# A change to a kernel

A Trainium2 kernel in raw Bass. Each change is traced through the code before it is run; then its result is given, and at the end why.

## The inputs

From the reference program:

~~~python
kernel_name = 'mk_dlrm_tower_d1_rec_r8_26dd7d'
~~~

The reference program's inputs, by name, type and shape:

~~~text
r_dense_features: float32 [512, 128]
ids: int32 [512, 26]
tbl_0: float32 [1250, 128]
tbl_1: float32 [1250, 128]
tbl_2: float32 [12500, 128]
tbl_3: float32 [1000, 128]
tbl_4: float32 [1000, 128]
tbl_5: float32 [1250, 128]
tbl_6: float32 [125000, 128]
tbl_7: float32 [1250, 128]
tbl_8: float32 [1000, 128]
tbl_9: float32 [1250, 128]
tbl_10: float32 [1000, 128]
tbl_11: float32 [1000, 128]
tbl_12: float32 [1250, 128]
tbl_13: float32 [12500, 128]
tbl_14: float32 [1000, 128]
tbl_15: float32 [1250, 128]
tbl_16: float32 [12500, 128]
tbl_17: float32 [1000, 128]
tbl_18: float32 [12500, 128]
tbl_19: float32 [1000, 128]
tbl_20: float32 [1000, 128]
tbl_21: float32 [12500, 128]
tbl_22: float32 [12500, 128]
tbl_23: float32 [12500, 128]
tbl_24: float32 [1000, 128]
tbl_25: float32 [1000, 128]
W_top1: float32 [607, 512]
b_top1: float32 [512]
W_top2: float32 [512, 256]
b_top2: float32 [256]
W_top3: float32 [256, 1]
~~~

## The kernel

This version passes the check below.

~~~python
from contextlib import ExitStack
import numpy as np
import concourse.bass as bass
from concourse import mybir
ALU = mybir.AluOpType
ACT = mybir.ActivationFunctionType
F32 = mybir.dt.float32
F32R = mybir.dt.float32r
BF16 = mybir.dt.bfloat16
I32 = mybir.dt.int32
P = 128
B = 512
D = 128
F = 26
N = F + 1
NPAD = 32
TILES = B // P
BANK = 512
H1, H2 = 512, 256
M1, M2 = H1 // P, H2 // P
ONEHOT_TABLES = [4, 10, 11, 19, 20, 24, 25, 3, 8, 14]
LOOKUP_FROM = [0] * 8 + [P, 2 * P]
V = 1000
CH = 8
CH_V = CH - 1
VP = V // CH
VP_A = VP // 16 * 16
NOH = len(ONEHOT_TABLES)
WHOLE = LOOKUP_FROM.count(0)
TABLE_RING = 4
WORK_RING = 2
ROWS_RING = 3
def is_gathered(f, t):
    return f not in ONEHOT_TABLES or t * P < LOOKUP_FROM[ONEHOT_TABLES.index(f)]
GATHERED = [f for f in range(F) if is_gathered(f, 0)]
SOURCES = [[f + 1 for f in GATHERED if is_gathered(f, t)] for t in range(TILES)]
GROUPS = [(t, s[i:i + 4]) for t, s in enumerate(SOURCES) for i in range(0, len(s), 4)]
GROUPS[-1:] = [(TILES - 1, GROUPS[-1][1][:-1]), (TILES - 1, GROUPS[-1][1][-1:])]
AFTER_LOOKUP = [[], [0], [1], [2], [3], [4], [5], [6, 7], [8], [9, 10]]
IN_MIDDLE = [[11], [14], [16]]
AT_END = [[12, 13], [15], [17, 18]]
ORDER = sum(AFTER_LOOKUP, [])
for _t in range(TILES - 1):
    ORDER += IN_MIDDLE[_t] + AT_END[_t]
assert ORDER == list(range(len(GROUPS)))
GROUPS_UP_TO = [sum(t <= tile for t, _ in GROUPS) for tile in range(TILES)]
WARM_UP = 14
HIGH, LOW = PARTS = range(2)
TRI = 3
TRIANGLE = []
_at = 0
for _i in range(0, N, TRI):
    TRIANGLE.append((_i, N - 1 - _i, _at))
    _at += TRI * (N - 1 - _i)
ZC = -(-_at // P)
ZUSED = _at
FIRST_COPIES = sum(at < P for _, _, at in TRIANGLE)
FIRST_ROWS = FIRST_COPIES * TRI
BY_VECTOR = len(TRIANGLE) - 2
def runs(features):
    out = []
    for slot, n in enumerate(features):
        if out and out[-1][1] + out[-1][2] == n:
            out[-1][2] += 1
        else:
            out.append([slot, n, 1])
    return out
def weight_rows():
    first_row = [D + sum(N - 1 - a for a in range(i)) for i in range(N)]
    out = []
    for i, length, at in TRIANGLE:
        for u in range(TRI):
            row, z, left = first_row[i + u], at + u * length, N - 1 - (i + u)
            if out and out[-1][0] + out[-1][2] == row and out[-1][1] + out[-1][2] == z:
                out[-1][2] += left
            elif left > 0:
                out.append([row, z, left])
    cut = []
    for row, z, left in out:
        while left:
            k = min(left, P - z % P)
            cut.append((row, z, k))
            row, z, left = row + k, z + k, left - k
    return cut
def build(nc, dense_by_column, ids, ids_by_table, tables, w1, b1, w2, b2, w3, identity, table_rows, out):
    with ExitStack() as ctx:
        def sb(name, shape, dt):
            return ctx.enter_context(nc.sbuf_tensor(name, shape, dt))
        def sem(name):
            return ctx.enter_context(nc.semaphore(name))
        ident_sb = sb("ident_sb", [P, P], F32)
        row_id = sb("row_id", [P, CH], F32)
        minus_row_id = sb("minus_row_id", [P, 1], F32)
        distance = sb("distance", [VP, B], F32)
        ident = ident_sb[:, :]
        zeros = sb("zeros", [P, BANK], BF16)
        ids_sb = sb("ids_sb", [P, TILES, F], I32)
        dense_sb = sb("dense_sb", [D, B], F32)
        rows_sb = sb("rows_sb", [P, ROWS_RING, len(GATHERED), D], F32)
        xt = sb("xt", [P, B, N], F32)
        table_sb = sb("table_sb", [VP, TABLE_RING, CH * D], F32)
        parts_sb = [sb(f"part{i}_sb", [VP, WORK_RING, CH * D], F32R) for i in PARTS]
        idrow = sb("idrow", [P, TABLE_RING, B], I32)
        onehot = sb("onehot", [VP, WORK_RING, CH, B], F32R)
        zz = sb("zz", [P, N + 1, NPAD], F32)
        z = sb("z", [P, ZC * P], F32)
        zt = sb("zt", [P, 2, ZC, P], F32)
        h1 = sb("h1", [P, 2, M1, P], F32)
        h2 = sb("h2", [P, TILES, M2, P], F32)
        w1z = sb("w1z", [P, ZC, H1], F32)
        w1d = sb("w1d", [P, 3, H1], F32)
        w2_sb = sb("w2_sb", [P, M1, H2], F32)
        w3_sb = sb("w3_sb", [P, M2], F32)
        b1_sb = sb("b1_sb", [P, M1], F32)
        b2_sb = sb("b2_sb", [P, M2], F32)
        y_sb = sb("y_sb", [P, P], F32)
        def bank(name, banks=1):
            return ctx.enter_context(nc.psum_tensor(name, [P, banks, BANK], F32))
        ps_a = bank("ps_a", 2)
        ps_rows = bank("ps_rows", 2)
        ps_gram = bank("ps_gram", 2)
        ps_z = bank("ps_z")
        ps_h2 = bank("ps_h2")
        SPB = NPAD // 2
        ids_landed = sem("ids_landed")
        ident_landed = sem("ident_landed")
        row_id_landed = sem("row_id_landed")
        dense_landed = sem("dense_landed")
        w1d_landed = sem("w1d_landed")
        w1z_landed = sem("w1z_landed")
        layers_landed = sem("layers_landed")
        idrow_landed = [sem(f"idrow_landed{i}") for i in range(TABLE_RING)]
        table_landed = [sem(f"table_landed{i}") for i in range(TABLE_RING)]
        group_landed = [sem(f"group_landed{g}") for g in range(len(GROUPS))]
        zeros_ready = sem("zeros_ready")
        w1z_zeroed = sem("w1z_zeroed")
        gram_zeroed = sem("gram_zeroed")
        w1d_summed = sem("w1d_summed")
        onehot_ready = sem("onehot_ready")
        last_onehot_ready = sem("last_onehot_ready")
        dense_copied = sem("dense_copied")
        row_id_negated = sem("row_id_negated")
        distance_ready = sem("distance_ready")
        part_ready = [sem(f"part{i}_ready") for i in PARTS]
        lookup_done = sem("lookup_done")
        lookup_copied = sem("lookup_copied")
        group_turned = sem("group_turned")
        group_copied = sem("group_copied")
        gram_done = sem("gram_done")
        blocks_turned = sem("blocks_turned")
        first_chunk_packed = sem("first_chunk_packed")
        triangle_packed = sem("triangle_packed")
        z_turned = sem("z_turned")
        z_copied = sem("z_copied")
        h1_done = sem("h1_done")
        h1_low_ready = sem("h1_low_ready")
        h1_high_ready = sem("h1_high_ready")
        h2_done = sem("h2_done")
        h2_ready = sem("h2_ready")
        y_done = sem("y_done")
        y_copied = sem("y_copied")
        stored = sem("stored")
        def diagonal(i, length):
            flat, step = zz[:, :, :].rearrange("p m n -> p (m n)"), NPAD + 1
            first = i * step + 1
            return flat[:, first:first + TRI * step].rearrange("p (r l) -> p r l", r=TRI)[:, :, 0:length]
        def z_bank(t, c):
            return ps_rows[:, 0, :] if t == TILES - 1 and c == 0 else ps_z[:, 0, :]
        def h2_block(t, m):
            return ps_rows[:, 1, 0:P] if t == TILES - 1 and m == M2 - 1 else ps_h2[:, 0, m * P:(m + 1) * P]
        def y_row(t):
            return ps_h2[NPAD * t:NPAD * t + 1, 0, H2:H2 + P]
        W1Z = weight_rows()
        block = ctx.enter_context(nc.Block())
        @block.sync
        def _(sp):
            def load_table(h):
                s, f = h % TABLE_RING, ONEHOT_TABLES[h]
                if h >= TABLE_RING:
                    sp.wait_ge(lookup_done, h - TABLE_RING + 1)
                sp.dma_start(idrow[:, s, :], ids_by_table[f:f + 1, :].to_broadcast([P, B])).then_inc(idrow_landed[s], 16)
                rows = tables[f].rearrange("(p c) d -> p (c d)", c=CH)
                sp.dma_start(table_sb[0:VP_A, s, :], rows[0:VP_A, :]).then_inc(table_landed[s], 16)
                sp.dma_start(table_sb[VP_A:VP, s, :], rows[VP_A:VP, :]).then_inc(table_landed[s], 16)
            sp.dma_start(ids_sb[:, :, :], ids.rearrange("(t p) f -> p t f", p=P)).then_inc(ids_landed, 16)
            sp.dma_start(row_id[:, :], table_rows).then_inc(row_id_landed, 16)
            load_table(0)
            sp.dma_start(ident_sb[:, :], identity).then_inc(ident_landed, 16)
            sp.dma_start(dense_sb[:, :], dense_by_column).then_inc(dense_landed, 16)
            for h in range(1, TABLE_RING):
                load_table(h)
            sp.wait_ge(w1z_zeroed, 1)
            per_table = -(-len(W1Z) // (NOH - TABLE_RING))
            for h in range(TABLE_RING, NOH):
                load_table(h)
                if h == TABLE_RING:
                    sp.dma_start(w1d[:, 0, :], w1[0:D, :]).then_inc(w1d_landed, 16)
                    sp.dma_start(w1d[:, 1, :], w1[w1.shape[0] - D:, :]).then_inc(w1d_landed, 16)
                first = (h - TABLE_RING) * per_table
                for row, at, count in W1Z[first:first + per_table]:
                    sp.dma_start(w1z[at % P:at % P + count, at // P, :], w1[row:row + count, :]).then_inc(w1z_landed, 16)
            sp.dma_start(w2_sb[:, :, :], w2.rearrange("(m p) n -> p m n", p=P)).then_inc(layers_landed, 16)
            with nc.allow_non_contiguous_dma(reason="biases and the last layer's weights: a value per partition"):
                sp.dma_start(w3_sb[:, :], w3.rearrange("(m p) o -> p (m o)", p=P)).then_inc(layers_landed, 16)
                sp.dma_start(b1_sb[:, :], b1.rearrange("(m p) -> p m", p=P)).then_inc(layers_landed, 16)
                sp.dma_start(b2_sb[:, :], b2.rearrange("(m p) -> p m", p=P)).then_inc(layers_landed, 16)
            sp.wait_ge(y_copied, TILES)
            sp.dma_start(out.rearrange("(t p) o -> t (o p)", p=P), y_sb[0:P:NPAD, :]).then_inc(stored, 16)
            sp.wait_ge(stored, 16)
        @block.gpsimd
        def _(pool):
            pool.wait_ge(ids_landed, 16)
            for g, (t, features) in enumerate(GROUPS):
                if t >= ROWS_RING and t != GROUPS[g - 1][0]:
                    pool.wait_ge(group_turned, GROUPS_UP_TO[t - ROWS_RING])
                for n in features:
                    f = n - 1
                    pool.indirect_dma_start(
                        rows_sb[:, t % ROWS_RING, GATHERED.index(f), :], None, tables[f],
                        bass.IndirectOffsetOnAxis(ids_sb[:, t, f:f + 1], 0),
                    ).then_inc(group_landed[g], 16)
        @block.tensor
        def _(pe):
            def lookup(h):
                w, lo = h % WORK_RING, LOOKUP_FROM[h]
                if h >= 2:
                    pe.wait_ge(lookup_copied, h - 1)
                for part in PARTS:
                    pe.wait_ge(part_ready[part], h + 1)
                    for c in range(CH):
                        if part == HIGH and c < CH_V:
                            pe.wait_ge(onehot_ready, CH_V * h + c + 1)
                        elif part == HIGH:
                            pe.wait_ge(last_onehot_ready, h + 1)
                        last = pe.matmul(ps_a[:, h % 2, lo:], parts_sb[part][:, w, c * D:(c + 1) * D],
                                         onehot[:, w, c, lo:], start=(part == HIGH and c == 0),
                                         stop=(part == LOW and c == CH - 1))
                last.then_inc(lookup_done, 1)
            def turn_group(g):
                t, features = GROUPS[g]
                if g >= 2:
                    pe.wait_ge(group_copied, g - 1)
                if g == 0:
                    pe.wait_ge(ident_landed, 16)
                pe.wait_ge(group_landed[g], 16 * len(features))
                for slot, n in enumerate(features):
                    last = pe.transpose(ps_rows[:, g % 2, slot * P:(slot + 1) * P],
                                        rows_sb[:, t % ROWS_RING, GATHERED.index(n - 1), :], ident)
                last.then_inc(group_turned, 1)
            def gram(t, half):
                if half == 0:
                    pe.wait_ge(group_copied, GROUPS_UP_TO[t])
                    pe.wait_ge(lookup_copied, sum(lo < (t + 1) * P for lo in LOOKUP_FROM))
                    if t == 0:
                        pe.wait_ge(dense_copied, 1)
                        pe.wait_ge(gram_zeroed, 1)
                    else:
                        pe.wait_ge(blocks_turned, t)
                for s in range(SPB):
                    for j in range(P // NPAD):
                        x = xt[:, t * P + j * NPAD + half * SPB + s, :]
                        last = pe.matmul(ps_gram[j * NPAD:j * NPAD + N, half, s * N:(s + 1) * N], x, x,
                                         start=True, stop=True)
                if half == 1:
                    last.then_inc(gram_done, 1)
            def turn_z(t, chunks):
                if t < TILES - 1:
                    pe.wait_ge(triangle_packed, t + 1)
                elif 0 in chunks:
                    pe.wait_ge(first_chunk_packed, 1)
                else:
                    pe.wait_ge(triangle_packed, t + 2)
                if t:
                    pe.wait_ge(z_copied, t)
                for c in chunks:
                    last = pe.transpose(z_bank(t, c)[:, c * P:(c + 1) * P], z[:, c * P:(c + 1) * P], ident)
                last.then_inc(z_turned, 1)
            def layer1_dense(t):
                if t == 0:
                    pe.wait_ge(w1d_summed, 1)
                    pe.wait_ge(lookup_copied, NOH)
                else:
                    pe.wait_ge(h1_low_ready, t)
                    pe.wait_ge(h1_high_ready, t)
                for m in range(M1):
                    pe.matmul(ps_a[:, m // 2, (m % 2) * P:(m % 2 + 1) * P], w1d[:, 2, m * P:(m + 1) * P],
                              dense_sb[:, t * P:(t + 1) * P], start=(m % 2 == 0), stop=False, skip_group_check=True)
            def layer1_pairs(t, k, chunks=range(ZC)):
                if k == 0:
                    if t == 0:
                        pe.wait_ge(w1z_landed, 16 * len(W1Z))
                    pe.wait_ge(z_copied, t + 1 + (t == TILES - 1 and ZC - 1 in chunks))
                for m in range(2 * k, 2 * k + 2):
                    for c in chunks:
                        last = pe.matmul(ps_a[:, k, (m % 2) * P:(m % 2 + 1) * P], w1z[:, c, m * P:(m + 1) * P],
                                         zt[:, t % 2, c, :], start=False, stop=(c == ZC - 1), skip_group_check=True)
                if ZC - 1 in chunks:
                    last.then_inc(h1_done, 1)
            def layer2(t, half):
                if half == 0:
                    pe.wait_ge(layers_landed, 64)
                    if t:
                        pe.wait_ge(h2_ready, M2 * t)
                pe.wait_ge(h1_high_ready if half else h1_low_ready, t + 1)
                for k in range(half * M1 // 2, (half + 1) * M1 // 2):
                    for m in range(M2):
                        last = pe.matmul(ps_h2[:, 0, m * P:(m + 1) * P], w2_sb[:, k, m * P:(m + 1) * P], h1[:, t % 2, k, :],
                                         start=(k == 0 and m == 0), stop=(k == M1 - 1), skip_group_check=True)
                if half:
                    last.then_inc(h2_done, 1)
            def layer2_last():
                t = TILES - 1
                pe.wait_ge(y_copied, t)
                for half, ready in enumerate((h1_low_ready, h1_high_ready)):
                    pe.wait_ge(ready, t + 1)
                    for m in range(M2):
                        for k in range(half * M1 // 2, (half + 1) * M1 // 2):
                            last = pe.matmul(h2_block(t, m), w2_sb[:, k, m * P:(m + 1) * P], h1[:, t % 2, k, :],
                                             start=(k == 0), stop=(k == M1 - 1))
                        if half:
                            last.then_inc(h2_done, 1)
            def layer3(tiles):
                for k in range(M2):
                    if tiles[-1] == TILES - 1:
                        pe.wait_ge(h2_ready, M2 * (TILES - 1) + k + 1)
                    elif k == 0:
                        pe.wait_ge(h2_ready, M2 * (tiles[-1] + 1))
                    for t in tiles:
                        last = pe.matmul(y_row(t), w3_sb[:, k:k + 1], h2[:, t, k, :],
                                         start=(k == 0), stop=(k == M2 - 1))
                last.then_inc(y_done, 1)
            pe.wait_ge(zeros_ready, 1)
            for _ in range(WARM_UP):
                pe.matmul(ps_z[:, 0, :], zeros[:, 0:P], zeros[:, :], start=True, stop=True)
            for h in range(WHOLE):
                lookup(h)
                for g in AFTER_LOOKUP[h]:
                    turn_group(g)
            for half in range(2):
                gram(0, half)
            for h in range(WHOLE, NOH):
                lookup(h)
                for g in AFTER_LOOKUP[h]:
                    turn_group(g)
            turn_z(0, range(ZC))
            layer1_dense(0)
            for t in range(TILES - 2):
                gram(t + 1, 0)
                layer1_pairs(t, 0)
                for g in IN_MIDDLE[t]:
                    turn_group(g)
                layer1_pairs(t, 1)
                gram(t + 1, 1)
                layer2(t, 0)
                layer2(t, 1)
                for g in AT_END[t]:
                    turn_group(g)
                turn_z(t + 1, range(ZC))
                layer1_dense(t + 1)
            t = TILES - 2
            layer1_pairs(t, 0)
            for g in IN_MIDDLE[t]:
                turn_group(g)
            layer1_pairs(t, 1)
            for g in AT_END[t][:-1]:
                turn_group(g)
            layer2(t, 0)
            turn_group(AT_END[t][-1])
            layer2(t, 1)
            t = TILES - 1
            for half in range(2):
                gram(t, half)
            layer1_dense(t)
            turn_z(t, range(1))
            layer3(range(TILES - 1))
            layer1_pairs(t, 0, range(1))
            turn_z(t, range(1, ZC))
            layer1_pairs(t, 1, range(1))
            layer1_pairs(t, 0, range(1, ZC))
            layer1_pairs(t, 1, range(1, ZC))
            layer2_last()
            layer3([t])
        @block.vector
        def _(dve):
            dve.memset(zeros[:, :], 0.0).then_inc(zeros_ready, 1)
            dve.memset(w1z[:, :, :], 0.0).then_inc(w1z_zeroed, 1)
            dve.memset(ps_gram[:, :, 0:SPB * N], 0.0).then_inc(gram_zeroed, 1)
            dve.wait_ge(row_id_landed, 16)
            def prepare_lookup(h):
                s, w = h % TABLE_RING, h % WORK_RING
                dve.wait_ge(idrow_landed[s], 16 * (h // TABLE_RING + 1))
                if h >= WORK_RING:
                    dve.wait_ge(lookup_done, h - WORK_RING + 1)
                for c in range(CH_V):
                    dve.tensor_scalar(onehot[:, w, c, LOOKUP_FROM[h]:], idrow[0:VP, s, LOOKUP_FROM[h]:],
                                      row_id[0:VP, c:c + 1], None, ALU.is_equal).then_inc(onehot_ready, 1)
                dve.wait_ge(part_ready[HIGH], h + 1)
                dve.tensor_tensor(parts_sb[LOW][:, w, :], table_sb[:, s, :], parts_sb[HIGH][:, w, :].bitcast(F32),
                                  ALU.subtract).then_inc(part_ready[LOW], 1)
            for h in range(NOH):
                prepare_lookup(h)
            dve.memset(z[:, ZUSED:], 0.0)
            dve.wait_ge(w1d_landed, 32)
            dve.tensor_tensor(w1d[:, 2, :], w1d[:, 0, :], w1d[:, 1, :], ALU.add).then_inc(w1d_summed, 1)
            for t in range(TILES):
                dve.wait_ge(gram_done, t + 1)
                if t:
                    dve.wait_ge(triangle_packed, t)
                blocks = ps_gram[:, :, 0:SPB * N].rearrange("p k (s m) -> p m k s", m=N)
                if t < TILES - 1:
                    dve.transpose(zz[:, 0:N, :], blocks).then_inc(blocks_turned, 1)
                    dve.wait_ge(blocks_turned, t + 1)
                else:
                    dve.transpose(zz[:, 0:FIRST_ROWS, :], blocks[:, 0:FIRST_ROWS]).then_inc(blocks_turned, 1)
                    dve.transpose(zz[:, FIRST_ROWS:N, :], blocks[:, FIRST_ROWS:N]).then_inc(blocks_turned, 1)
                    dve.wait_ge(blocks_turned, t + 2)
                if t:
                    dve.wait_ge(z_turned, t)
                for i, length, at in TRIANGLE if t < TILES - 1 else TRIANGLE[FIRST_COPIES:BY_VECTOR]:
                    last = dve.tensor_copy(
                        z[:, at:at + TRI * length].rearrange("p (r l) -> p r l", r=TRI),
                        diagonal(i, length))
                last.then_inc(triangle_packed, 1)
                dve.wait_ge(h1_done, 2 * (t + 1))
                if t == 0:
                    dve.wait_ge(layers_landed, 64)
                if t >= 2:
                    dve.wait_ge(h2_done, t - 1)
                for m in range(M1 // 2, M1):
                    last = dve.tensor_scalar(h1[:, t % 2, m, :], ps_a[:, 1, (m % 2) * P:(m % 2 + 1) * P],
                                             b1_sb[:, m:m + 1], 0.0, ALU.add, ALU.max)
                last.then_inc(h1_high_ready, 1)
        @block.scalar
        def _(act):
            def round_table(h):
                s, w = h % TABLE_RING, h % WORK_RING
                act.wait_ge(table_landed[s], 32 * (h // TABLE_RING + 1))
                if h >= WORK_RING:
                    act.wait_ge(lookup_done, h - WORK_RING + 1)
                act.copy(parts_sb[HIGH][:, w, :], table_sb[:, s, :]).then_inc(part_ready[HIGH], 1)
            def last_onehot(h):
                s, w, lo = h % TABLE_RING, h % WORK_RING, LOOKUP_FROM[h]
                act.wait_ge(idrow_landed[s], 16 * (h // TABLE_RING + 1))
                if h == 0:
                    act.wait_ge(row_id_negated, 1)
                else:
                    act.wait_ge(last_onehot_ready, h)
                act.activation(distance[:, lo:], idrow[0:VP, s, lo:], ACT.Abs, bias=minus_row_id[0:VP, :]) \
                   .then_inc(distance_ready, 1)
                if h >= WORK_RING:
                    act.wait_ge(lookup_done, h - WORK_RING + 1)
                act.wait_ge(distance_ready, h + 1)
                act.activation(onehot[:, w, CH - 1, lo:], distance[:, lo:], ACT.Relu, bias=1.0, scale=-1.0) \
                   .then_inc(last_onehot_ready, 1)
            def copy_lookup(h):
                act.wait_ge(lookup_done, h + 1)
                lo = LOOKUP_FROM[h]
                act.copy(xt[:, lo:, ONEHOT_TABLES[h] + 1], ps_a[:, h % 2, lo:]).then_inc(lookup_copied, 1)
            def copy_group(g):
                t, features = GROUPS[g]
                act.wait_ge(group_turned, g + 1)
                for slot, n, count in runs(features):
                    last = act.copy(
                        xt[:, t * P:(t + 1) * P, n:n + count],
                        ps_rows[:, g % 2, slot * P:(slot + count) * P].rearrange("p (n b) -> p b n", n=count))
                last.then_inc(group_copied, 1)
            def pack_triangle(copies, turned, packed):
                act.wait_ge(blocks_turned, turned)
                act.wait_ge(z_turned, TILES - 1)
                for i, length, at in copies:
                    last = act.copy(z[:, at:at + TRI * length].rearrange("p (r l) -> p r l", r=TRI),
                                    diagonal(i, length))
                last.then_inc(packed, 1)
            def copy_z(t, chunks=range(ZC)):
                first, count = chunks[0], len(chunks)
                act.wait_ge(z_turned, t + 1 + (first > 0))
                if t >= 2:
                    act.wait_ge(h1_done, 2 * (t - 1))
                act.copy(zt[:, t % 2, first:first + count, :],
                         z_bank(t, first)[:, first * P:(first + count) * P].rearrange("p (c b) -> p c b", c=count)) \
                   .then_inc(z_copied, 1)
            def relu1_low(t):
                act.wait_ge(h1_done, 2 * t + 1)
                if t == 0:
                    act.wait_ge(layers_landed, 64)
                if t >= 2:
                    act.wait_ge(h2_done, t - 1)
                for m in range(M1 // 2):
                    last = act.activation(h1[:, t % 2, m, :], ps_a[:, 0, m * P:(m + 1) * P], ACT.Relu, bias=b1_sb[:, m:m + 1])
                last.then_inc(h1_low_ready, 1)
            def relu2(t):
                for m in range(M2):
                    act.wait_ge(h2_done, t + 1 + (m if t == TILES - 1 else 0))
                    act.activation(h2[:, t, m, :], h2_block(t, m), ACT.Relu, bias=b2_sb[:, m:m + 1]) \
                       .then_inc(h2_ready, 1)
            def copy_y(t):
                act.wait_ge(y_done, 2 if t == TILES - 1 else 1)
                act.copy(y_sb[NPAD * t:NPAD * t + 1, :], y_row(t)).then_inc(y_copied, 1)
            act.wait_ge(row_id_landed, 16)
            act.mul(minus_row_id[:, :], row_id[:, CH - 1:CH], -1.0).then_inc(row_id_negated, 1)
            for h in range(WORK_RING):
                last_onehot(h)
                round_table(h)
            act.wait_ge(dense_landed, 16)
            act.copy(xt[:, :, 0], dense_sb[:, :]).then_inc(dense_copied, 1)
            for h in range(NOH):
                copy_lookup(h)
                if h + WORK_RING < NOH:
                    round_table(h + WORK_RING)
                    last_onehot(h + WORK_RING)
                for g in AFTER_LOOKUP[h]:
                    copy_group(g)
            copy_z(0)
            for t in range(TILES - 2):
                relu1_low(t)
                for g in IN_MIDDLE[t]:
                    copy_group(g)
                relu2(t)
                for g in AT_END[t]:
                    copy_group(g)
                copy_z(t + 1)
            t = TILES - 2
            relu1_low(t)
            for g in IN_MIDDLE[t] + AT_END[t]:
                copy_group(g)
            relu2(t)
            pack_triangle(TRIANGLE[:FIRST_COPIES], TILES, first_chunk_packed)
            copy_z(t + 1, range(1))
            pack_triangle(TRIANGLE[BY_VECTOR:], TILES + 1, triangle_packed)
            copy_z(t + 1, range(1, ZC))
            for t in range(TILES - 1):
                copy_y(t)
            t = TILES - 1
            relu1_low(t)
            relu2(t)
            copy_y(t)
_INPUTS = ["ids"] + [f"tbl_{f}" for f in range(F)] + ["W_top1", "b_top1", "W_top2", "b_top2", "W_top3"]
def kernel(**inputs):
    import concourse.bacc as bacc
    from concourse.bass_utils import run_bass_kernel_spmd
    nc = bacc.Bacc("TRN2", target_bir_lowering=False, num_devices=1)
    arrays = {name: np.ascontiguousarray(inputs[name]) for name in _INPUTS}
    arrays["dense_by_column"] = np.ascontiguousarray(np.asarray(inputs["r_dense_features"]).T)
    arrays["ids_by_table"] = np.ascontiguousarray(np.asarray(inputs["ids"]).T)
    arrays["identity"] = np.eye(P, dtype=np.float32)
    arrays["table_rows"] = np.arange(P * CH, dtype=np.float32).reshape(P, CH)
    a = {name: nc.dram_tensor(name, x.shape, mybir.dt.from_np(x.dtype), kind="ExternalInput").ap()
         for name, x in arrays.items()}
    out = nc.dram_tensor("y", (B, 1), F32, kind="ExternalOutput").ap()
    build(nc, a["dense_by_column"], a["ids"], a["ids_by_table"], [a[f"tbl_{f}"] for f in range(F)],
          a["W_top1"], a["b_top1"], a["W_top2"], a["b_top2"], a["W_top3"], a["identity"], a["table_rows"], out)
    result = run_bass_kernel_spmd(nc, [arrays], core_ids=[0])
    return result.results[0]["y"]
~~~

## The check

Each version is built for the chip and then run in the instruction-level simulator with its race detector on. The run must end, and the outputs must be finite and agree with the reference within bounds. A version can fail by a data race, a semaphore race, a deadlock, NaN or inf, wrong values, a read of memory that it has not written, or a refusal by the build. The simulator fills memory that was never written with NaN and refuses most reads of bytes that still belong to an earlier tile.

## Change 1, to the kernel above

~~~diff
--- before.py
+++ after.py
@@ -106,14 +106,15 @@
         z = sb("z", [P, ZC * P], F32)
         zt = sb("zt", [P, 2, ZC, P], F32)
         h1 = sb("h1", [P, 2, M1, P], F32)
-        h2 = sb("h2", [P, TILES, M2, P], F32)
+        relu2_w3 = sb("relu2_w3", [P, H2], F32)
         w1z = sb("w1z", [P, ZC, H1], F32)
         w1d = sb("w1d", [P, 3, H1], F32)
         w2_sb = sb("w2_sb", [P, M1, H2], F32)
-        w3_sb = sb("w3_sb", [P, M2], F32)
+        w3_sb = sb("w3_sb", [P, H2], F32)
         b1_sb = sb("b1_sb", [P, M1], F32)
-        b2_sb = sb("b2_sb", [P, M2], F32)
-        y_sb = sb("y_sb", [P, P], F32)
+        b2_sb = sb("b2_sb", [1, H2], F32)
+        ones = sb("ones", [1, P], F32)
+        y_sb = sb("y_sb", [P, TILES], F32)
         def bank(name, banks=1):
             return ctx.enter_context(nc.psum_tensor(name, [P, banks, BANK], F32))
         ps_a = bank("ps_a", 2)
@@ -156,9 +157,8 @@
         h1_low_ready = sem("h1_low_ready")
         h1_high_ready = sem("h1_high_ready")
         h2_done = sem("h2_done")
-        h2_ready = sem("h2_ready")
-        y_done = sem("y_done")
-        y_copied = sem("y_copied")
+        ones_ready = sem("ones_ready")
+        y_ready = sem("y_ready")
         stored = sem("stored")
         def diagonal(i, length):
             flat, step = zz[:, :, :].rearrange("p m n -> p (m n)"), NPAD + 1
@@ -166,10 +166,8 @@
             return flat[:, first:first + TRI * step].rearrange("p (r l) -> p r l", r=TRI)[:, :, 0:length]
         def z_bank(t, c):
             return ps_rows[:, 0, :] if t == TILES - 1 and c == 0 else ps_z[:, 0, :]
-        def h2_block(t, m):
-            return ps_rows[:, 1, 0:P] if t == TILES - 1 and m == M2 - 1 else ps_h2[:, 0, m * P:(m + 1) * P]
-        def y_row(t):
-            return ps_h2[NPAD * t:NPAD * t + 1, 0, H2:H2 + P]
+        def h2_rows(t):
+            return ps_h2[:, 0, t % 2 * H2:(t % 2 + 1) * H2]
         W1Z = weight_rows()
         block = ctx.enter_context(nc.Block())
         @block.sync
@@ -201,12 +199,15 @@
                     sp.dma_start(w1z[at % P:at % P + count, at // P, :], w1[row:row + count, :]).then_inc(w1z_landed, 16)
             sp.dma_start(w2_sb[:, :, :], w2.rearrange("(m p) n -> p m n", p=P)).then_inc(layers_landed, 16)
             with nc.allow_non_contiguous_dma(reason="biases and the last layer's weights: a value per partition"):
-                sp.dma_start(w3_sb[:, :], w3.rearrange("(m p) o -> p (m o)", p=P)).then_inc(layers_landed, 16)
                 sp.dma_start(b1_sb[:, :], b1.rearrange("(m p) -> p m", p=P)).then_inc(layers_landed, 16)
-                sp.dma_start(b2_sb[:, :], b2.rearrange("(m p) -> p m", p=P)).then_inc(layers_landed, 16)
-            sp.wait_ge(y_copied, TILES)
-            sp.dma_start(out.rearrange("(t p) o -> t (o p)", p=P), y_sb[0:P:NPAD, :]).then_inc(stored, 16)
-            sp.wait_ge(stored, 16)
+            sp.dma_start(w3_sb[:, :], w3.rearrange("n o -> o n").to_broadcast([P, H2])).then_inc(layers_landed, 16)
+            sp.dma_start(b2_sb[:, :], b2.rearrange("(o n) -> o n", o=1)).then_inc(layers_landed, 16)
+            with nc.allow_non_contiguous_dma(reason="the result: a value per partition"):
+                for first, count in ((0, TILES - 1), (TILES - 1, 1)):
+                    sp.wait_ge(y_ready, first + count)
+                    sp.dma_start(out[first * P:(first + count) * P, :].rearrange("(t p) o -> p (t o)", p=P),
+                                 y_sb[:, first:first + count]).then_inc(stored, 16)
+            sp.wait_ge(stored, 32)
         @block.gpsimd
         def _(pool):
             pool.wait_ge(ids_landed, 16)
@@ -296,39 +297,19 @@
                                          zt[:, t % 2, c, :], start=False, stop=(c == ZC - 1), skip_group_check=True)
                 if ZC - 1 in chunks:
                     last.then_inc(h1_done, 1)
+            def layer2_bias(t):
+                if t == 0:
+                    pe.wait_ge(layers_landed, 64)
+                    pe.wait_ge(ones_ready, 1)
+                if t >= 2:
+                    pe.wait_ge(y_ready, t - 1)
+                pe.matmul(h2_rows(t), ones[:, :], b2_sb[:, :], start=True, stop=False)
             def layer2(t, half):
-                if half == 0:
-                    pe.wait_ge(layers_landed, 64)
-                    if t:
-                        pe.wait_ge(h2_ready, M2 * t)
                 pe.wait_ge(h1_high_ready if half else h1_low_ready, t + 1)
                 for k in range(half * M1 // 2, (half + 1) * M1 // 2):
-                    for m in range(M2):
-                        last = pe.matmul(ps_h2[:, 0, m * P:(m + 1) * P], w2_sb[:, k, m * P:(m + 1) * P], h1[:, t % 2, k, :],
-                                         start=(k == 0 and m == 0), stop=(k == M1 - 1), skip_group_check=True)
+                    last = pe.matmul(h2_rows(t), h1[:, t % 2, k, :], w2_sb[:, k, :], start=False, stop=(k == M1 - 1))
                 if half:
                     last.then_inc(h2_done, 1)
-            def layer2_last():
-                t = TILES - 1
-                pe.wait_ge(y_copied, t)
-                for half, ready in enumerate((h1_low_ready, h1_high_ready)):
-                    pe.wait_ge(ready, t + 1)
-                    for m in range(M2):
-                        for k in range(half * M1 // 2, (half + 1) * M1 // 2):
-                            last = pe.matmul(h2_block(t, m), w2_sb[:, k, m * P:(m + 1) * P], h1[:, t % 2, k, :],
-                                             start=(k == 0), stop=(k == M1 - 1))
-                        if half:
-                            last.then_inc(h2_done, 1)
-            def layer3(tiles):
-                for k in range(M2):
-                    if tiles[-1] == TILES - 1:
-                        pe.wait_ge(h2_ready, M2 * (TILES - 1) + k + 1)
-                    elif k == 0:
-                        pe.wait_ge(h2_ready, M2 * (tiles[-1] + 1))
-                    for t in tiles:
-                        last = pe.matmul(y_row(t), w3_sb[:, k:k + 1], h2[:, t, k, :],
-                                         start=(k == 0), stop=(k == M2 - 1))
-                last.then_inc(y_done, 1)
             pe.wait_ge(zeros_ready, 1)
             for _ in range(WARM_UP):
                 pe.matmul(ps_z[:, 0, :], zeros[:, 0:P], zeros[:, :], start=True, stop=True)
@@ -351,6 +332,7 @@
                     turn_group(g)
                 layer1_pairs(t, 1)
                 gram(t + 1, 1)
+                layer2_bias(t)
                 layer2(t, 0)
                 layer2(t, 1)
                 for g in AT_END[t]:
@@ -364,6 +346,7 @@
             layer1_pairs(t, 1)
             for g in AT_END[t][:-1]:
                 turn_group(g)
+            layer2_bias(t)
             layer2(t, 0)
             turn_group(AT_END[t][-1])
             layer2(t, 1)
@@ -372,17 +355,18 @@
                 gram(t, half)
             layer1_dense(t)
             turn_z(t, range(1))
-            layer3(range(TILES - 1))
+            layer2_bias(t)
             layer1_pairs(t, 0, range(1))
             turn_z(t, range(1, ZC))
             layer1_pairs(t, 1, range(1))
             layer1_pairs(t, 0, range(1, ZC))
             layer1_pairs(t, 1, range(1, ZC))
-            layer2_last()
-            layer3([t])
+            for half in range(2):
+                layer2(t, half)
         @block.vector
         def _(dve):
             dve.memset(zeros[:, :], 0.0).then_inc(zeros_ready, 1)
+            dve.memset(ones[:, :], 1.0).then_inc(ones_ready, 1)
             dve.memset(w1z[:, :, :], 0.0).then_inc(w1z_zeroed, 1)
             dve.memset(ps_gram[:, :, 0:SPB * N], 0.0).then_inc(gram_zeroed, 1)
             dve.wait_ge(row_id_landed, 16)
@@ -402,6 +386,12 @@
             dve.memset(z[:, ZUSED:], 0.0)
             dve.wait_ge(w1d_landed, 32)
             dve.tensor_tensor(w1d[:, 2, :], w1d[:, 0, :], w1d[:, 1, :], ALU.add).then_inc(w1d_summed, 1)
+            def layer3(t):
+                dve.wait_ge(h2_done, t + 1)
+                if t:
+                    dve.wait_ge(y_ready, t)
+                dve.scalar_tensor_tensor(relu2_w3[:, :], h2_rows(t), 0.0, w3_sb[:, :], ALU.max, ALU.mult,
+                                         accum_out=y_sb[:, t:t + 1]).then_inc(y_ready, 1)
             for t in range(TILES):
                 dve.wait_ge(gram_done, t + 1)
                 if t:
@@ -421,6 +411,8 @@
                         z[:, at:at + TRI * length].rearrange("p (r l) -> p r l", r=TRI),
                         diagonal(i, length))
                 last.then_inc(triangle_packed, 1)
+                if 0 < t < TILES - 1:
+                    layer3(t - 1)
                 dve.wait_ge(h1_done, 2 * (t + 1))
                 if t == 0:
                     dve.wait_ge(layers_landed, 64)
@@ -430,6 +422,8 @@
                     last = dve.tensor_scalar(h1[:, t % 2, m, :], ps_a[:, 1, (m % 2) * P:(m % 2 + 1) * P],
                                              b1_sb[:, m:m + 1], 0.0, ALU.add, ALU.max)
                 last.then_inc(h1_high_ready, 1)
+                if t >= TILES - 2:
+                    layer3(t)
         @block.scalar
         def _(act):
             def round_table(h):
@@ -488,14 +482,6 @@
                 for m in range(M1 // 2):
                     last = act.activation(h1[:, t % 2, m, :], ps_a[:, 0, m * P:(m + 1) * P], ACT.Relu, bias=b1_sb[:, m:m + 1])
                 last.then_inc(h1_low_ready, 1)
-            def relu2(t):
-                for m in range(M2):
-                    act.wait_ge(h2_done, t + 1 + (m if t == TILES - 1 else 0))
-                    act.activation(h2[:, t, m, :], h2_block(t, m), ACT.Relu, bias=b2_sb[:, m:m + 1]) \
-                       .then_inc(h2_ready, 1)
-            def copy_y(t):
-                act.wait_ge(y_done, 2 if t == TILES - 1 else 1)
-                act.copy(y_sb[NPAD * t:NPAD * t + 1, :], y_row(t)).then_inc(y_copied, 1)
             act.wait_ge(row_id_landed, 16)
             act.mul(minus_row_id[:, :], row_id[:, CH - 1:CH], -1.0).then_inc(row_id_negated, 1)
             for h in range(WORK_RING):
@@ -515,7 +501,6 @@
                 relu1_low(t)
                 for g in IN_MIDDLE[t]:
                     copy_group(g)
-                relu2(t)
                 for g in AT_END[t]:
                     copy_group(g)
                 copy_z(t + 1)
@@ -523,17 +508,13 @@
             relu1_low(t)
             for g in IN_MIDDLE[t] + AT_END[t]:
                 copy_group(g)
-            relu2(t)
             pack_triangle(TRIANGLE[:FIRST_COPIES], TILES, first_chunk_packed)
             copy_z(t + 1, range(1))
             pack_triangle(TRIANGLE[BY_VECTOR:], TILES + 1, triangle_packed)
             copy_z(t + 1, range(1, ZC))
             for t in range(TILES - 1):
-                copy_y(t)
-            t = TILES - 1
+                t = TILES - 1
             relu1_low(t)
-            relu2(t)
-            copy_y(t)
 _INPUTS = ["ids"] + [f"tbl_{f}" for f in range(F)] + ["W_top1", "b_top1", "W_top2", "b_top2", "W_top3"]
 def kernel(**inputs):
     import concourse.bacc as bacc
~~~

### Trace

1. The hunks in order.
- Buffers: `h2` goes; `relu2_w3` [128,256] is new. `w3_sb` becomes [128,256], `b2_sb` [1,256], `ones` [1,128] and `y_sb` [128,4].
- Semaphores: `h2_ready`, `y_done`, `y_copied` go; `ones_ready`, `y_ready` come.
- `h2_rows(t)` replaces `h2_block` and `y_row`: columns 0..255 or 256..511 of the single bank `ps_h2`.
- SP: new loads of `w3_sb` and `b2_sb`; two stores of `y_sb` behind `y_ready` 3 and 4; final wait 32.
- PE: `layer2_bias` is new, `layer2` swaps operands, `layer2_last` and `layer3` go.
- DVE: memset of `ones`; `layer3(t)` reads `ps_h2` and writes `y_sb`.
- ACT: `relu2` and `copy_y` go; the remaining loop sets `t = TILES - 1`.

2. Space per partition. Removed: 4096 (`h2`) + 8 + 8 + 512 = 4624 bytes. Added: 1024 + 1024 + 1024 + 512 + 16 = 3600. SBUF use shrinks by 1024 bytes. PSUM stays 2+2+2+1+1 = 8 banks.

3. Loads. `layers_landed` now has `w2_sb`, `b1_sb`, `w3_sb`, `b2_sb`: four times 16 = 64, which matches all waits for 64. `w3.rearrange("n o -> o n")` is a contiguous row of 256 broadcast over 128 partitions, as `ids_by_table` already is. `b2` as [1,256] is contiguous. Every byte of both tiles is written. DVE passes `dve.wait_ge(layers_landed, 64)` at t=0 before `layer3(0)` at t=1, and PE waits for it in `layer2_bias(0)`. This closes.

4. Arithmetic. The bias matmul has K=1: `ones` [1,128] against `b2_sb` [1,256] puts b2[n] in every batch row. `layer2` uses `h1[:, t % 2, k, :]` [128 features,128 batch] as stationary and `w2_sb[:, k, :]` [128,256] as moving, giving [batch,256], inside one bank. Four k steps add with `start=False`, the last with `stop=True`. `scalar_tensor_tensor` forms max(x,0)*w3, and its accumulator output should give the row sum in `y_sb[:, t]`. One input is PSUM and one SBUF, which is allowed: the PSUM page of the Trainium skill limits VectorE to at most one PSUM tensor input. The quadrants of the inputs start at 0. The values look right.

5. Does `start=True` in `layer2_bias(t)` spoil the other half? It clears bits over the whole 2 KiB bank, not data. `layer2(t-1, 1)` was issued earlier on PE and had its stop at k=3, so no partial sum of tile t-1 is open. Between `layer2_bias(3)` and `layer2(3, 0)` PE writes only `ps_a`, `ps_z` banks. Sums stay right.

6. Output. `y_ready` rises 1..4 by DVE alone. SP stores columns 0..2 after 3 and column 3 after 4; each `out` piece is "(t p) o -> p (t o)", disjoint. `stored` reaches 32 and is waited for only at 32. `layer3(t)` waits `y_ready` t before overwriting `relu2_w3`. Closed.

7. Deadlock. DVE iteration 1 signals `triangle_packed` 2, then waits `h2_done` 1. PE issues `layer2(0,1)` after `gram(1,1)`, needing `h1_high_ready` 1 from DVE iteration 0: available. Iteration 2 waits `h2_done` 2, given before `turn_z(2)`. `layer3(2)` follows `h1_high_ready` 3 and needs `h2_done` 3, which needs `group_copied` 17 from ACT, not blocked by DVE. `layer2_bias(3)` needs `y_ready` 2, given in iteration 2. `layer3(3)` needs `h2_done` 4, after `h1_high_ready` 4. No cycle.

8. Removed waits. `h2_ready` and `y_copied` guarded `h2`, `ps_h2` and `ps_rows[:,1]`. `turn_z(3, range(1))` writes `ps_rows` bank 0; `gram(3,0)` has waited `group_copied` 19, so all group reads are over. `ps_z` writes still wait `z_copied`. `h1[t%2]` rewrites still wait `h2_done` t-1 on both ACT and DVE. `triangle_packed` from ACT still comes after `blocks_turned` 5, after DVE's wait for 3. The odd ACT loop leaves t=3 and then `relu1_low(3)` runs once. Closed.

9. `ones_ready`: the memset precedes it, and PE waits 1 before the first bias matmul. Closed.

10. `ps_h2` between PE and DVE. Same half: `layer2_bias(2)` waits `y_ready` 1, so `layer3(0)` has read half 0; `layer2_bias(3)` waits `y_ready` 2 for half 1. No bytes overlap unordered. Other half, same bank: what orders `layer2_bias(1)` against `layer3(0)`? DVE iteration 1 does transpose (`blocks_turned` 2), packing (`triangle_packed` 2), `layer3(0)`, then `h1_high_ready` 2. PE passes `turn_z(1)` with `triangle_packed` 2, `layer1_dense(1)` with `h1_high_ready` 1, `gram(2,0)` with `blocks_turned` 2, `layer1_pairs(1,0)` with `z_copied` 2, group 14, `layer1_pairs(1,1)`, `gram(2,1)`, then `layer2_bias(1)`, which has no wait as t < 2. `layer2(1,0)` waits `h1_low_ready` 2, an ACT signal that follows `h1_done` 3. Every signal used comes before `layer3(0)` on DVE or from another engine that has by then waited for no DVE signal from `layer3(0)` on. The first wait that covers `layer3(0)` is `h1_high_ready` 2, in `layer2(1,1)`. So the bias matmul and two more writes of bank `ps_h2` are unordered with the DVE read of that bank.

11. Same at t=2: `layer2_bias(2)` waits only `y_ready` 1 while `layer3(1)` reads columns 256..511 of the bank. At t=3, `turn_z(3, range(1))` waits `first_chunk_packed`, which follows `blocks_turned` 4, issued on DVE's in-order queue after `layer3(2)`; that case is closed.

12. How near in time are they? `layer3(0)` starts right after `triangle_packed` 2, with `h2_done` 1 already given, and takes well under a microsecond for 256 elements. PE first does transposes, a 64-matmul `gram` half and all pair matmuls. An actual overlap is unlikely on the usual schedule. The PSUM page of the Trainium skill says a TensorE write and a VectorE access of one bank and quadrant collide even at disjoint columns, and that the guard must be by bank. The old code ordered such pairs even with disjoint columns: `pe.wait_ge(y_copied, t)` in `layer2_last`, and the last `h2_block` moved to `ps_rows`.

13. Weighing. Arithmetic, counts, space and progress hold. The one fault is the PSUM bank `ps_h2`, shared by `layer3(t-1)` on DVE and `layer2_bias(t)`, `layer2(t,0)` on PE for t=1 and 2, with no ordering semaphore. If the detector judges by order and bank, it reports this first at t=1; if by bytes or by actual overlap, the version passes. The forecast is a bank conflict, with real doubt.

Verdict before the run: it fails with a data race (chance of passing: 44 in 100).

### Result

The version failed with a data race.

~~~text
PsumBankConflict: PSUM bank conflict (core 0): PE WRITE(ps_h2) and the earlier DVE READ(ps_h2) both use PSUM bank 7, partitions 0-31, and nothing orders them: the earlier instruction is DVE instruction #109 and engine PE is only synchronized with DVE instructions through #108.
Prior Instruction I-1521 : DVE TensorScalarPtr wait:S[h2_done]>=1 out=[dt.float32@relu2_w3_set:[[256, 128], [1, 256]], dt.float32@y_sb_set:[[4, 128], [1, 1]]] in=[dt.float32@ps_h2_set:[[512, 128], [1, 256]], 0, dt.float32@w3_sb_set:[[256, 128], [1, 256]]] op0=AluOpType.max reverse0=False op1=AluOpType.mult reverse1=False apply_transpose=False is_tensor_scalar_addr=False is_scalar_tensor_tensor=True is_tensor_tensor_scan=False negate_second_output=False  update:S[y_ready]++1
Current Instruction I-1147 :  PE Matmult out=[dt.float32@ps_h2_set+256:[[512, 128], [1, 256]]] in=[dt.float32@b2_sb_set:[[256, 1], [1, 256]], dt.float32@ones_set:[[128, 1], [1, 128]]] start_tensor_calc=True stop_tensor_calc=False tile_size=(32, 128) tile_position=(0, 0) 
~~~

## Trying a fix

Step 10 found it: PE I-1147 is `layer2_bias(1)` writing `ps_h2` from column 256, and DVE I-1521, #109, is `layer3(0)` reading columns 0 to 255 of bank 7. PE is synchronized only through #108. The guard must cover the bank: `y_ready` t.

~~~diff
--- before.py
+++ after.py
@@ -302,6 +302,6 @@
                     pe.wait_ge(layers_landed, 64)
                     pe.wait_ge(ones_ready, 1)
-                if t >= 2:
-                    pe.wait_ge(y_ready, t - 1)
+                if t:
+                    pe.wait_ge(y_ready, t)
                 pe.matmul(h2_rows(t), ones[:, :], b2_sb[:, :], start=True, stop=False)
             def layer2(t, half):
~~~

Each bias matmul now follows every earlier `layer3` read of the bank, and both `layer2` halves follow it on PE. `layer3(0)`, `layer3(1)` and `layer3(2)` need `h2_done` 1, 2 and 3, all issued before the new waits, so no cycle appears. Counts and space stay. What remains is a hidden fault in the accumulator's arithmetic or in the never-reached last stores; passing is likely. Chance of passing: 90 in 100.

The patched version passed the check.

The run confirms the order and values: no other fault appeared, and the accumulator and both stores passed; the patched version was not run on a chip. The patch cures the fault. At t=3 the wait adds no order, since `first_chunk_packed` already followed `layer3(2)`. At t=1 and 2 it gives up the intended overlap of `layer2_bias(t)` and `layer2(t, 0)` with `layer3(t-1)`, so the two halves of `ps_h2` now gain nothing.

## Why change 1 failed

The deciding rule, from the message and the PSUM page of the Trainium skill, is that accesses are guarded per bank and quadrant, even at disjoint columns. Before the change, `pe.wait_ge(h2_ready, M2 * t)` at the head of `layer2` made PE wait for ACT's reads of the bank.

A chip could be harmed: the page gives `PSUM_COLLISION` and wrong data where a TensorE write meets a VectorE read in time. PE has much work before the bias matmul, so an overlap looks unlikely from the code, but nothing rules it out.

The trace in hindsight. Step 10 decided it: it names the pair and the missing wait. One count is false. Step 12 says PE first does "a 64-matmul `gram` half"; after `triangle_packed` 2 and before `layer2_bias(1)` PE runs `gram(2, 0)` and `gram(2, 1)`, 2 × 64 = 128 matmuls. This makes overlap less likely but leaves the order missing. Step 13 left open whether the detector goes by bank and order, by bytes or by actual overlap; the result settles bank and order. The pair of step 11 at t=2 is gone in the patched version, where `layer2_bias(2)` waits for `y_ready` 2.

To carry over. When a PSUM result is double-buffered in two halves of one bank, check that each TensorE write is ordered, by its own wait or through other signals, with the other engine's accesses to the other half in the same quadrants too, since the guard goes by bank and quadrant and not by column.
